# A change to a kernel

A Trainium2 kernel in raw Bass. Each change is traced through the code before it is run; then its result is given, and at the end why.

## The inputs

From the reference program:

~~~python
kernel_name = 'mk_perceiver_d2_seqx_r4_52f1ef'
~~~

The reference program's inputs, by name, type and shape:

~~~text
x: float32 [8, 64, 256]
ctx_1024: float32 [8, 1024, 256]
mask_BxSxS2_bk0: bool [8, 64, 1024]
L0_xattn_Wq: float32 [256, 256]
L0_xattn_Wkv: float32 [512, 256]
L0_xattn_Wo: float32 [256, 256]
L0_xattn_nbias: float32 [1]
L0_attn_W_B: float32 [256, 256]
L0_attn_b_B: float32 [256]
L0_attn_W_C: float32 [256, 256]
L0_attn_b_C: float32 [256]
L0_attn_W_dt1: float32 [256, 64]
L0_attn_b_dt1: float32 [64]
L0_attn_W_dt2: float32 [64, 256]
L0_attn_b_dt2: float32 [256]
L0_attn_omega_base: float32 [256]
L0_attn_D: float32 [256]
L0_attn_W_out: float32 [256, 256]
L0_attn_b_out: float32 [256]
L0_ffn_q_w: float32 [256, 256]
L0_ffn_q_b: float32 [256]
L0_ffn_k_w: float32 [256, 128]
L0_ffn_k_b: float32 [128]
L0_ffn_v_w: float32 [256, 128]
L0_ffn_v_b: float32 [128]
L0_ffn_o_w: float32 [256, 256]
L0_ffn_o_b: float32 [256]
L0_ffn_router_w: float32 [256, 8]
L0_ffn_router_b: float32 [8]
L0_ffn_w1: float32 [8, 256, 512]
L0_ffn_b1: float32 [8, 512]
L0_ffn_w2: float32 [8, 512, 256]
L0_ffn_b2: float32 [8, 256]
L1_xattn_w_q: float32 [256, 1024]
L1_xattn_w_k: float32 [256, 1024]
L1_xattn_w_v: float32 [256, 1024]
L1_xattn_w_o: float32 [1024, 256]
L1_attn_Wq: float32 [256, 512]
L1_attn_bq: float32 [512]
L1_attn_Wk: float32 [256, 512]
L1_attn_bk: float32 [512]
L1_attn_Wv: float32 [256, 512]
L1_attn_bv: float32 [512]
L1_attn_Wo: float32 [512, 256]
L1_attn_bo: float32 [256]
L1_attn_alpha: float32 [8, 64]
L1_attn_aug_param: float32 [1, 8, 64]
L1_attn_ln_scale: float32 [256]
L1_attn_ln_bias: float32 [256]
L1_ffn_Wg: float32 [256, 8]
L1_ffn_bg: float32 [8]
L1_ffn_W1: float32 [8, 256, 1024]
L1_ffn_b1: float32 [8, 1024]
L1_ffn_W2: float32 [8, 1024, 256]
L1_ffn_b2: float32 [8, 256]
~~~

## The kernel

This version passes the check below. Parts that the changes do not touch are left out, as marked.

~~~python
import concourse.bass as bass
from concourse import mybir
from contextlib import ExitStack
F32 = mybir.dt.float32
F32R = mybir.dt.float32r
BF16 = mybir.dt.bfloat16
U8 = mybir.dt.uint8
ALU = mybir.AluOpType
ACT = mybir.ActivationFunctionType
AX = mybir.AxisListType.X
P = 128
B, T, D = 8, 64, 256
NT = B * T
TT = NT // P
DC = D // P
S = 1024
KT = S // P
E = 8
# ... lines 19 to 35 left out
    def step(ins, wait=True):
# ... lines 37 to 41 left out
class Core:
    def __init__(self, nc, ctx):
        self.nc, self.ctx, self.sems = nc, ctx, []
        self.x = self.sb("resid", [P, TT, D])
        self.xn = self.sb("xn", [P, TT, D])
# ... lines 47 to 65 left out
    def warm(self, bank, count):
        for _ in range(count):
            self.nc.tensor.matmul(self.bank(bank)[:, 0:P], self.ident[:], self.ident[:], start=True, stop=True)
    def bank(self, i):
        return self.ps[i // 2][:, 512 * (i % 2):512 * (i % 2) + 512]
class Norm:
    def __init__(self, core, tag):
# ... lines 73 to 75 left out
        self.xn = core.sem(tag + "_xn_ready")
# ... lines 77 to 84 left out
    def vector_norm(self, eng, step, src, dst, eps, ready, first=0):
# ... lines 86 to 89 left out
        for j in range(TT):
            nc.vector.tensor_scalar(dst[:, j, :], src[:, j, :], c.meanvar[:, j, 0:1], c.rstd[:, j:j + 1],
                                    ALU.subtract, ALU.mult).then_inc(ready, 1)
# ... lines 93 to 99 left out
    def vector(self, eng, step, first=0):
        c, nc = self.c, self.c.nc
        self.vector_norm(eng, step, c.x, c.xn, LN_EPS, self.xn, first)
# ... lines 103 to 121 left out
    def tensor(self, eng, warm=12, between=0):
        c, nc = self.c, self.c.nc
        c.warm(7, warm)
        self.tensor_turn(eng)
        c.warm(7, between)
        eng.wait_ge(self.xnT, DC)
    def tensor_turn(self, eng):
        c, nc = self.c, self.c.nc
        for j in range(TT):
            eng.wait_ge(self.xn, j + 1)
            for k in range(DC):
                last = nc.tensor.transpose(c.bank(k)[:, j * P:(j + 1) * P], c.xn[:, j, k * P:(k + 1) * P],
                                           c.ident[:])
            last.then_inc(self.xnT_psum, 1)
def product3(nc, out, a, b, start, stop, skip=False):
    for n, (i, j) in enumerate(((0, 0), (0, 1), (1, 0))):
        last = nc.tensor.matmul(out, a[i], b[j], start=start and n == 0, stop=stop and n == 2,
                                skip_group_check=skip)
    return last
def xattn0(core, x_d, ctxT_d, maskT_d, wqT_d, wkvT_d, woT_d, nbias_d):
# ... lines 142 to 145 left out
    NU, NP = 4, 4
# ... lines 147 to 149 left out
    with ExitStack() as ctx:
# ... lines 151 to 173 left out
        pr = sb("pr", [P, NP, H * T])
# ... lines 175 to 244 left out
        def _(act):
# ... lines 246 to 281 left out
            def squares(n):
                act.wait_ge(u_ready, n + 1)
                if n >= NP:
                    act.wait_ge(pv, n - NP + 1)
                A.activation(pr[:, n % NP, :], u[:, n % NU, :], ACT.Square, bias=nb[:],
# ... lines 287 to 337 left out
        def _(dve):
            V = nc.vector
            step = stepper(dve, dve_step)
            def remainder_first(h, c):
                half = slice(512 * h, 512 * h + 512)
                dve.wait_ge(hi_ready, DC * h + c + 1)
                V.tensor_tensor(ctx_lo[0][:, c, half], ctxT[:, c, half], ctx_hi[0][:, c, half].bitcast(F32),
                                ALU.subtract).then_inc(lo_ready, 1)
            def remainder_weights(i):
                cols = slice(D * i, D * i + D)
                dve.wait_ge(w_hi, i + 1)
                V.tensor_tensor(wkv_lo[:, :, cols], wkv[:, :, cols], wkv_hi[:, :, cols].bitcast(F32), ALU.subtract
                                ).then_inc(w_lo, 1)
            def remainder(b, c):
                dve.wait_ge(hi_ready, split_count(b, c))
                V.tensor_tensor(ctx_lo[b % 2][:, c, :], ctxT[:, c, :], ctx_hi[b % 2][:, c, :].bitcast(F32),
                                ALU.subtract).then_inc(lo_ready, 1)
# ... lines 355 to 390 left out
            norm.vector_norm(dve, step, x, core.xn, LN_EPS, norm.xn)
# ... lines 392 to 418 left out
        def _(pe):
# ... lines 420 to 460 left out
            def outputs(n):
                b, k = n // KT, n % KT
                bank = core.bank(6 + b % 2)
                prob = pr[:, n % NP, :].rearrange("p (r c g t) -> p r c g t", r=RT, c=DC, g=2)
# ... lines 465 to 471 left out
                for c in range(DC):
                    for g in range(2):
                        col = T * (2 * c + g)
                        for j in range(4):
                            last = t.matmul(bank[32 * j:32 * j + 32, col:col + T], v[b % 2][:, k, 8 * c + 2 * j + g, :],
                                            prob[:, j, c, g, :], start=k == 0 and c == 0 and g == 0,
                                            stop=k == KT - 1, skip_group_check=True)
# ... lines 479 to 494 left out
            core.warm(7, 15)
# ... lines 496 to 532 left out
            core.warm(0, 7)
            project(TT - 1)
def log1p_factors():
# ... lines 536 to 542 left out
    pairs += [(-(p + q) / 2, -((p - q) / 2) ** 2) for p, q in zip(real[::2], real[1::2])]
    return float(poly.coef[-1]), pairs
def memory0(core, a):
# ... lines 546 to 550 left out
    with ExitStack() as ctx:
# ... lines 552 to 581 left out
        x, xn, xnT = core.x, core.xn, core.xnT
# ... lines 583 to 598 left out
        def _(pool):
# ... lines 600 to 615 left out
            pool.wait_ge(norm.xn, TT)
            step(g.tensor_tensor(base[:], xn[:], bc(skip[:], 1, TT), ALU.mult))
# ... lines 618 to 647 left out
        def _(dve):
# ... lines 649 to 660 left out
            def reduce(h):
                dve.wait_ge(phi_psum, h + 1)
                step(V.tensor_scalar(part(turns, h), sums(2, h), MAGIC, None, ALU.add))
                V.scalar_tensor_tensor(part(below, h), part(turns, h), MAGIC, sums(2, h), ALU.subtract, ALU.subtract
# ... lines 665 to 682 left out
            for h in range(HALVES):
                dve.wait_ge(b_psum, h + 1)
                step(V.tensor_tensor(part(content, h), sums(4, h), part(xn, h), ALU.mult), h == 1)
# ... lines 686 to 702 left out
        def _(pe):
# ... lines 704 to 706 left out
            def bias(bank, i):
                t.matmul(core.bank(bank), share[:], bc(rows[:, i, :], 1, 2), start=True,
                         stop=False, skip_group_check=True)
            def project(first, lhsT, w, j):
                for c in range(DC):
                    last = t.matmul(tile(first, j), lhsT[:, c, j * P:(j + 1) * P], w[:, c, :], start=False,
                                    stop=c == DC - 1, skip_group_check=True)
# ... lines 714 to 724 left out
            core.warm(7, 3)
# ... lines 726 to 775 left out
class Gate:
# ... lines 777 to 798 left out
    def vector(self, dve, step):
        V = self.c.nc.vector
# ... lines 801 to 807 left out
        V.tensor_tensor(p[:], p[:], bc(self.mx[:], 2, E), ALU.subtract).then_inc(self.shifted, 1)
# ... lines 809 to 842 left out
class Experts:
    LAG, RH, RG = 2, 4, 4
    def __init__(self, core, ctx, tag, gate, hidden, func, in_ready, in_count):
# ... lines 846 to 849 left out
        NF, HF = self.NF, self.NF // 2
# ... lines 851 to 895 left out
    def low(self, pool, e, i):
        raw, (hi, lo) = self.parts()[i]
        pool.wait_ge(self.hi[i], e + 1)
        self.c.nc.gpsimd.tensor_tensor(lo[:], raw[:], hi[:].bitcast(F32), ALU.subtract).then_inc(self.lo[i], 1)
# ... lines 900 to 912 left out
    def high(self, act, e, i):
        raw, (hi, _) = self.parts()[i]
        NF, HF = self.NF, self.HF
# ... lines 916 to 922 left out
    def scalar(self, act, inT):
        A, NF = self.c.nc.scalar, self.NF
# ... lines 925 to 946 left out
    def vector(self, dve, step, inT):
        V, x = self.c.nc.vector, self.c.x
        def low(e, f):
            dve.wait_ge(self.h_hi, self.NF * e + f + 1)
            V.tensor_tensor(self.hp[1][:, f % self.RG, :], self.h[:, f % self.RH, :],
                            self.hp[0][:, f % self.RG, :].bitcast(F32), ALU.subtract).then_inc(self.h_lo, 1)
# ... lines 953 to 965 left out
        V.tensor_tensor(self.inp[1][:], inT[:], self.inp[0][:].bitcast(F32), ALU.subtract).then_inc(self.in_lo, 1)
# ... lines 967 to 1034 left out
class Mixture:
    def __init__(self, core, ctx, tag, top, hidden, func, scale, in_ready, weights):
# ... lines 1037 to 1039 left out
        self.experts = Experts(core, ctx, tag, self.gate, hidden, func, in_ready, DC)
        self.pool_step, self.dve_step = core.sem(tag + "_pool_step"), core.sem(tag + "_dve_step")
    def prepare_sync(self, sp):
        self.gate.sync(sp, self.rw, self.rb)
        self.experts.sync_first(sp, self.w1, self.b1, self.w2, self.b2)
    def prepare_gpsimd(self, pool):
        self.gate.gpsimd(stepper(pool, self.pool_step))
        self.experts.gpsimd_first(pool)
    def prepare_scalar(self, act):
        self.experts.scalar_first(act)
    def run(self, inT, norm, finished):
        with self.c.nc.Block() as block:
            @block.sync
            def _(sp):
                self.experts.sync(sp, self.w1, self.w2)
            @block.gpsimd
            def _(pool):
                self.c.nc.clear_and_free_semaphores(finished)
                self.experts.gpsimd(pool)
            @block.scalar
            def _(act):
                if norm:
                    norm.scalar(act)
                self.experts.scalar(act, inT)
            @block.vector
            def _(dve):
# ... lines 1066 to 1068 left out
                self.experts.vector(dve, step, inT)
            @block.tensor
            def _(pe):
# ... lines 1072 to 1074 left out
                self.experts.tensor(pe)
                self.c.warm(0, 5)
def ffn0(core, a):
# ... lines 1078 to 1084 left out
    with ExitStack() as ctx:
# ... lines 1086 to 1091 left out
        x, xn, xnT = core.x, core.xn, core.xnT
        with ExitStack() as inner:
# ... lines 1094 to 1128 left out
            def _(pool):
# ... lines 1130 to 1144 left out
                pool.wait_ge(norm.xn, TT)
                g.tensor_tensor(x[:], x[:], xn[:], ALU.add).then_inc(x_hs, 1)
                mixture.prepare_gpsimd(pool)
            @block.scalar
            def _(act):
# ... lines 1150 to 1191 left out
                for j in range(TT):
# ... lines 1193 to 1197 left out
                    mixture.experts.high(act, 0, (0, 2, 1, 3)[j])
# ... lines 1199 to 1202 left out
            def _(dve):
# ... lines 1204 to 1208 left out
                def shifted(j):
# ... lines 1210 to 1212 left out
                    V.tensor_tensor(pr[:, j, :, :], sp, bc(mx[:, j, :], 2, T), ALU.subtract
# ... lines 1214 to 1323 left out
def xattn1(core, a, finished, early):
# ... lines 1325 to 1327 left out
    NG = HP // 2
    x, xn, xnT = core.x, core.xn, core.xnT
    with ExitStack() as ctx:
# ... lines 1331 to 1341 left out
        pr = [xn[:].rearrange("p j d -> p (j d)"), xnT[:].rearrange("p c n -> p (c n)")]
# ... lines 1343 to 1358 left out
        def dve_queries(dve, b, half):
            cols = slice(HALF * P * half, HALF * P * (half + 1))
            dve.wait_ge(qb_hi, 2 * b + half + 3)
            nc.vector.tensor_tensor(qb[1][:, :, cols], queries_of(b, half), qb[0][:, :, cols].bitcast(F32),
                                    ALU.subtract).then_inc(qb_lo, 1)
        def pool_features(pool, b):
            hi, lo = cT[b % 2]
            for i in range(4):
                c, cols = i // 2, slice(S // 2 * (i % 2), S // 2 * (i % 2 + 1))
                pool.wait_ge(t_hi, 2 * b + c + 1)
                nc.gpsimd.tensor_tensor(lo[:, c, cols], rawT[:, c, cols], hi[:, c, cols].bitcast(F32),
                                        ALU.subtract).then_inc(t_lo, 1)
# ... lines 1371 to 1401 left out
        with ExitStack() as inner:
# ... lines 1403 to 1491 left out
            def _(pool):
                nc.clear_and_free_semaphores(finished)
                for i in range(4):
                    pool.wait_ge(wk_hi, i + 1)
                    ps = slice(2 * i, 2 * i + 2)
                    nc.gpsimd.tensor_tensor(wk2[1][:, ps, :], wk[:, ps, :], wk2[0][:, ps, :].bitcast(F32),
                                            ALU.subtract).then_inc(wk_lo, 1)
                pool_features(pool, 0)
                early.gpsimd()
                def keys(b, c):
                    for i in range(2):
                        ks, cols = slice(KM // 2 * i, KM // 2 * (i + 1)), slice(c * P, c * P + P)
                        pool.wait_ge(n_hi, 2 * b + c + 1)
                        nc.gpsimd.tensor_tensor(cN[1][:, ks, cols], raw[:, ks, cols], cN[0][:, ks, cols].bitcast(F32),
                                                ALU.subtract).then_inc(n_lo, 1)
# ... lines 1507 to 1515 left out
                nc.gpsimd.tensor_tensor(wo2[1], wo, wo2[0].bitcast(F32), ALU.subtract).then_inc(wo_lo, 1)
# ... lines 1517 to 1629 left out
            def _(dve):
# ... lines 1631 to 1636 left out
                def low(n):
                    dve.wait_ge(hi_ready, n + 1)
                    nc.vector.tensor_tensor(moved(pT_lo, n), moved(pT_lo, n).bitcast(F32), moved(pT_hi, n).bitcast(F32),
                                            ALU.subtract).then_inc(lo_dve, 1)
                def rest(p):
                    dve.wait_ge(oT_act, p + 1)
                    nc.vector.tensor_tensor(o2[1][:, p % 4, :], core.bank(p % 4), o2[0][:, p % 4, :].bitcast(F32), ALU.subtract
                                            ).then_inc(oT_dve, 1)
                def query(p):
                    dve.wait_ge(q_hi, p + 1)
                    nc.vector.tensor_tensor(q2[1][p // 4][:, p % 4, :], core.bank(2 + p % 2),
                                            q2[0][p // 4][:, p % 4, :].bitcast(F32), ALU.subtract).then_inc(q_lo, 1)
# ... lines 1649 to 1652 left out
                def first_queries(i):
                    dve.wait_ge(qb_hi, i + 1)
                    nc.vector.tensor_tensor(qb[1][:, :, quarter(i)], qc[:, :, 0, quarter(i)],
                                            qb[0][:, :, quarter(i)].bitcast(F32), ALU.subtract).then_inc(qb_lo, 1)
# ... lines 1657 to 1717 left out
            def _(pe):
# ... lines 1719 to 1831 left out
                core.warm(0, 5)
def attn1(core, a, mixture, finished):
# ... lines 1834 to 1838 left out
    x, xn, xnT = core.x, core.xn, core.xnT
    with ExitStack() as ctx:
# ... lines 1841 to 1886 left out
        def _(pool):
# ... lines 1888 to 1909 left out
            pool.wait_ge(norm.xn, TT)
# ... lines 1911 to 1938 left out
        def _(dve):
# ... lines 1940 to 1953 left out
            V.tensor_tensor(at[:], lg, bc(mx[:], 2, H), ALU.subtract).then_inc(shifted, 1)
# ... lines 1955 to 1976 left out
            for j in range(TT):
                step(V.scalar_tensor_tensor(y[:, j, :], Y(j), core.meanvar[:, j, 0:1], lns[:], ALU.subtract, ALU.mult),
# ... lines 1979 to 1990 left out
        def _(pe):
# ... lines 1992 to 2003 left out
            pe.wait_ge(k_in, 16)
            pe.wait_ge(const, 4)
            def sums(c):
                pe.wait_ge(prod_ready, c + 1)
                for j in range(TT):
                    last = t.matmul(core.bank(0)[:, j * H:(j + 1) * H], prod[:, c, j * P:(j + 1) * P], sel[:, c, :],
                                    start=c == j == 0, stop=c == HC - 1, skip_group_check=True)
                return last
            def row(c):
                pe.wait_ge(atT_ready, 1)
                t.matmul(core.bank(2 + c), selT[:, c, :], atT[:], start=True, stop=True).then_inc(row_psum, 1)
            for c in range(HC):
                project(wk, 4, k_psum, prod_ready, c, c + 1)
                if c >= 1:
                    sums(c - 1)
            sums(HC - 1).then_inc(s_psum, 1)
            pe.wait_ge(v_in, 16)
            project(wv, 6, v_psum, v_ready, 0, 1)
            pe.wait_ge(at_ready, 1)
            for j in range(TT):
                last = t.transpose(core.bank(1)[0:H, j * P:(j + 1) * P], at[:, j, :], core.ident[:])
            last.then_inc(atT_psum, 1)
            project(wv, 6, v_psum, v_ready, 1, 2)
            row(0)
            row(1)
            project(wv, 6, v_psum, v_ready, 2, 3)
            row(2)
            project(wv, 6, v_psum, v_ready, 3, 4)
            row(3)
            pe.wait_ge(o_in, 16)
            pe.wait_ge(end_in, 48)
            pe.wait_ge(v_ready, HC)
            for j in range(TT):
                t.matmul(Y(j), share[:], bo[:], start=True, stop=False, skip_group_check=True)
            for c in range(HC):
                if c < HC - 1:
                    pe.wait_ge(o_ready, c + 1)
                else:
                    pe.wait_ge(last_ready, 1)
                for j in range(TT):
                    last = t.matmul(Y(j), prod[:, c, j * P:(j + 1) * P], wo[:, c, :], start=False, stop=c == HC - 1,
                                    skip_group_check=True)
                    if c == HC - 1:
                        last.then_inc(y_psum, 1)
            core.warm(2, 18)
            for j in range(TT):
                pe.wait_ge(x_out, j + 1)
# ... lines 2051 to 2056 stand in the diff
    def __init__(self, core, tag, w1_d):
        self.c, self.w1_d = core, w1_d
        self.w1 = core.sb(tag + "_w1_0", [P, DC, 8 * P])
        self.zero = core.sb(tag + "_zero", [P, D])
        self.y_rows = core.nc.dram_tensor(tag + "_y_rows", (self.SLOTS, D), F32).ap()
        self.x_rows = core.nc.dram_tensor(tag + "_x_rows", (self.SLOTS, D), F32).ap()
        sem = lambda name: core.sem(tag + "_" + name)
        self.w1_in, self.zeroed, self.zero_out = sem("w1_0_in"), sem("zeroed"), sem("zero_out")
    def gpsimd(self):
        self.c.nc.gpsimd.memset(self.zero[:], 0.0).then_inc(self.zeroed, 1)
    def sync(self, sp):
        sp.dma_start(self.w1[:], self.w1_d[0, :, :].rearrange("(c p) f -> p c f", p=P)).then_inc(self.w1_in, 16)
        sp.wait_ge(self.zeroed, 1)
        first = self.SLOTS - self.DIRECT * P
        sp.dma_start(self.y_rows[first:, :].rearrange("(i p) d -> p i d", p=P),
                     bc(self.zero[:], 1, self.DIRECT)).then_inc(self.zero_out, 16)
        sp.dma_start(self.x_rows[4 * P:, :].rearrange("(i p) d -> p i d", p=P),
                     bc(self.zero[:], 1, self.SLOTS // P - 4)).then_inc(self.zero_out, 16)
    ZEROS = 32
class Routed:
    RING = 8
    EARLY = 6
    BS = 64
    def __init__(self, core, ctx, tag, weights, norm, out_d, early):
        self.c, self.tag, self.norm, self.out_d, self.early = core, tag, norm, out_d, early
        self.rw_d, self.rb_d, self.w1_d, self.b1_d, self.w2_d, self.b2_d = weights
        self.F = 8 * P
        self.NF = self.F // P
        self.EXTRA = (NT - 1) // self.BS
        self.NB = E + self.EXTRA
        self.NP = (self.NB + 1) // 2
        self.NG = (self.NP + 1) // 2
        sb = lambda name, shape, dt=F32: core.sb(tag + name, shape, dt, ctx)
        self.w1 = [early.w1] + [sb(f"_w1_{i}", [P, DC, self.F]) for i in range(1, self.EARLY)]
        self.w2 = [sb(f"_w2_{i}", [P, self.NF, D]) for i in range(self.EARLY)]
        self.b1 = [sb(f"_b1_{i}", [P, self.F]) for i in range(self.EARLY // 2 - 1)]
        self.rw, self.rb = sb("_gate_w", [P, DC, E]), sb("_gate_b", [P, E])
        self.slots = sb("_slots", [P, 4 * P])
        self.rows = sb("_rows", [P, self.NP])
        self.order, self.first = sb("_order", [P, E]), sb("_first", [P, E])
        self.steps, self.index = sb("_steps", [P, self.EXTRA]), sb("_index", [P, self.EXTRA])
        self.tri, self.one = sb("_tri", [P, P], BF16), sb("_one", [P, P], BF16)
        self.eye, self.ones = sb("_eye", [P, P], BF16), sb("_ones", [P, P])
        sem = lambda name: core.sem(tag + "_" + name)
        self.gate_in, self.b_in, self.const = sem("gate_in"), sem("b_in"), sem("const")
        self.pool_step = sem("pool_step")
        self.w1_in = [early.w1_in] + [sem(f"w1_{i}_in") for i in range(1, self.RING)]
        self.w2_in = [sem(f"w2_{i}_in") for i in range(self.RING)]
        self.b1_in = [sem(f"b1_{i}_in") for i in range(self.RING // 2)]
    def load_w1(self, sp, k, e):
        one = slice(e, e + 1) if isinstance(e, int) else bass.ds(e, 1)
        i = k % self.RING
        sp.dma_start(self.w1[i][:], self.w1_d[one, :, :].rearrange("o (c p) f -> (o p) c f", p=P)
                     ).then_inc(self.w1_in[i], 16)
    def load_w2(self, sp, k, e):
        one = slice(e, e + 1) if isinstance(e, int) else bass.ds(e, 1)
        i = k % self.RING
        sp.dma_start(self.w2[i][:], self.w2_d[one, :, :].rearrange("o (f p) d -> (o p) f d", p=P)
                     ).then_inc(self.w2_in[i], 16)
    def load_b1(self, sp, k, e):
        one = slice(e, e + 1) if isinstance(e, int) else bass.ds(e, 1)
        p, first = k // 2, self.BS * (k % 2)
        i = p % (self.RING // 2)
        if k == self.NB - 1:
            for half in range(2):
                cols = slice(self.F // 2 * half, self.F // 2 * (half + 1))
                sp.dma_start(self.b1[i][self.BS * half:self.BS * (half + 1), 0:self.F // 2],
                             self.b1_d[one, cols].rearrange("o f -> (o f)").partition_broadcast(self.BS)
                             ).then_inc(self.b1_in[i], 16)
            return
        sp.dma_start(self.b1[i][first:first + self.BS, :],
                     self.b1_d[one, :].rearrange("o f -> (o f)").partition_broadcast(self.BS)
                     ).then_inc(self.b1_in[i], 16)
    def blocks(self, p):
        return [k for k in (2 * p, 2 * p + 1) if k < self.NB]
    def prepare_sync(self, sp):
        sp.dma_start(self.rw[:], self.rw_d.rearrange("(c p) e -> p c e", p=P)).then_inc(self.gate_in, 16)
        sp.dma_start(self.rb[:], self.rb_d.partition_broadcast(P)).then_inc(self.gate_in, 16)
        for k in range(self.EARLY):
            if k > 0:
                self.load_w1(sp, k, k)
            if k < self.EARLY - 2:
                self.load_b1(sp, k, k)
            self.load_w2(sp, k, k)
    CONSTANTS = 10
    def prepare_gpsimd(self, pool):
# ... lines 2143 to 2146 left out
        step(g.iota(self.rows[:], [[P, self.NP]], base=0, channel_multiplier=1, **exact))
# ... lines 2148 to 2159 left out
        last = self.NP - 1
# ... lines 2161 to 2163 left out
    def run(self):
        core, nc, norm, tag = self.c, self.c.nc, self.norm, self.tag
        x, xn, xnT = core.x, core.xn, core.xnT
        NP, NG, NF, RING, EXTRA, BS = self.NP, self.NG, self.NF, self.RING, self.EXTRA, self.BS
        NCH = 2 * NP - 1
        RP = RING // 2
        alone = lambda p: p == NP - 1
        steps = lambda p: [n for n in (2 * p, 2 * p + 1) if n < NCH]
        with ExitStack() as ctx:
            sb = lambda name, shape, dt=F32: core.sb(tag + name, shape, dt, ctx)
            sem = lambda name: core.sem(tag + "_" + name)
            late = range(self.EARLY, RING)
            self.w1 += [sb(f"_w1_{i}", [P, DC, self.F]) for i in late]
            self.w2 += [sb(f"_w2_{i}", [P, NF, D]) for i in late]
            self.b1 += [sb(f"_b1_{i}", [P, self.F]) for i in range(len(self.b1), RP)]
            self.b2 = sb("_b2", [E, D])
            xs = [sb("_x_" + n, [P, TT, D], F32R) for n in ("hi", "lo")]
            lg, ex = sb("_lg", [P, TT, E]), sb("_ex", [P, TT, E])
            mx, sm, top = sb("_mx", [P, TT]), sb("_sm", [P, TT]), sb("_top", [P, TT])
            cand, best = sb("_cand", [P, TT, E]), sb("_best", [P, TT])
            mine = sb("_mine", [P, TT, E], BF16)
            mineT = sb("_mineT", [E, NT])
            more, extra = sb("_more", [P, E, EXTRA]), sb("_extra", [P, E])
            last_x, first_x, jump = sb("_last_x", [P, E]), sb("_first_x", [P, E]), sb("_jump", [P, E])
            over, place = sb("_over", [P, TT, E]), sb("_place", [P, TT])
            slot = sb("_slot", [P, TT])
            before, owner = sb("_before", [P, EXTRA, E]), sb("_owner", [P, EXTRA])
            expert = sb("_expert", [P, EXTRA], mybir.dt.int32)
            perm = [sb(f"_perm{i}", [P, TT, 2 * P], F32R) for i in range(2)]
            permT = [sb(f"_permT{i}", [P, NT], F32R) for i in range(2)]
            diag, slotrow = sb("_diag", [P, TT, P]), sb("_slotrow", [P, NT])
            xg = [sb(f"_xg{i}", [P, DC, 2 * P]) for i in range(2)]
            h = [sb(f"_h{i}", [P, 4 * P]) for i in range(2)]
            hT = [sb(f"_hT{i}", [P, 4, P]) for i in range(2)]
            y = [[sb(f"_y{i}_{n}", [P, D], F32R) for n in ("hi", "lo")] for i in range(2)]
            whole = [xnT[:, i, 0:D] for i in range(2)]
            back, place32 = xn, sb("_place32", [P, TT], mybir.dt.uint32)
            early, VIA = self.early, NP - self.early.DIRECT
            place_ready, y_out, y_back = sem("place_ready"), [sem("y_out_even"), sem("y_out_odd")], [sem(f"y_back_{i}") for i in range(2)]
            xr = [xnT[:, :, D:NT], sb("_xr", [P, 2, D])[:]]
            x_put, x_in = sem("x_put"), [sem(f"x_in_{i}") for i in range(2)]
            dve_step = sem("dve_step")
            shift = sb("_shift", [P, TT])
            shift_ready, colsum, totals = sem("shift_ready"), sem("colsum"), sem("totals")
            xs_hi, xs_lo = sem("xs_hi"), sem("xs_lo")
            logits, shifted, exped, mine_ready = sem("logits"), sem("shifted"), sem("exped"), sem("mine_ready")
            counts, mineT_psum, mineT_ready = sem("counts"), sem("mineT_psum"), sem("mineT_ready")
            expert_ready, diag_ready = sem("expert_ready"), sem("diag_ready")
            row_psum, row_ready = sem("row_psum"), sem("row_ready")
            perm_ready, permT_ready = sem("perm_ready"), sem("permT_ready")
            g_psum, xg_ready, h_psum, h_biased = sem("g_psum"), sem("xg_ready"), sem("h_psum"), sem("h_biased")
            h_ready, hT_psum, hT_ready, y_psum = sem("h_ready"), sem("hT_psum"), sem("hT_ready"), sem("y_psum")
            y_hi, y_lo, placed = sem("y_hi"), sem("y_lo"), sem("placed")
            x_out, stored, x_via = sem("x_out"), sem("stored"), sem("x_via")
            gather_bank, y_bank, route_bank, sums_bank = core.bank(0), core.bank(1), core.bank(7), core.bank(3)
            h_bank = lambda n: core.bank(2 + n % 2)
            hT_bank = lambda n: core.bank(4 if n % 2 == 0 else 7)
            acc = lambda j: core.bank(5 + j // 2)[:, D * (j % 2):D * (j % 2) + D]
# ... lines 2222 to 2237 stand in the diff
                        self.load_w1(sp, k, k)
                    self.load_b1(sp, k, k)
                    if k >= self.EARLY:
# ... lines 2241 to 2248 stand in the diff
                    sp.dma_start(rows[:, 2 * i:2 * i + 2, :], x[:, 2 * i:2 * i + 2, :]).then_inc(stored, 16)
                sp.wait_ge(stored, 32)
            @block.gpsimd
# ... lines 2252 to 2259 stand in the diff
                for j in range(TT):
                    g.indirect_dma_start(early.x_rows, rows(j), xn[:, j, :], None).then_inc(x_put, 16)
                pool.wait_ge(x_put, 16 * TT)
                pool.wait_ge(g_psum, 1)
                for i in range(2):
                    g.dma_start(xr[i], early.x_rows[2 * P * (i + 2):2 * P * (i + 3), :].rearrange("(i p) d -> p i d", p=P)
                                ).then_inc(x_in[i], 16)
                for p in range(VIA):
                    pool.wait_ge(y_hi, p + 1)
                    g.dma_start(early.y_rows[P * p:P * p + P, :], whole[p % 2]).then_inc(y_out[p % 2], 16)
                for i in range(2):
                    pool.wait_ge(y_out[i], 16 * VIA // 2)
                pool.wait_ge(xs_lo, 1)
                for j in range(TT):
                    g.indirect_dma_start(back[:, j, :], None, early.y_rows, rows(j)).then_inc(y_back[j // 2], 16)
            @block.scalar
            def _(act):
                A = nc.scalar
                act.wait_ge(norm.xnT_psum, TT)
                A.copy(xnT[:, 0, :], core.bank(4)).then_inc(norm.xnT, 1)
                norm.scalar_std(act)
                A.copy(xnT[:, 1, :], core.bank(5)).then_inc(norm.xnT, 1)
                act.wait_ge(shift_ready, 1)
                for j in range(TT):
                    A.activation(xn[:, j, :], x[:, j, :], ACT.Identity, bias=shift[:, j:j + 1],
                                 scale=core.rstd[:, j:j + 1]).then_inc(norm.xn, 1)
                act.wait_ge(norm.xn, TT)
                A.copy(xs[0][:], xn[:]).then_inc(xs_hi, 1)
                act.wait_ge(shifted, 1)
                A.activation(ex[:], lg[:], ACT.Exp).then_inc(exped, 1)
                act.wait_ge(mineT_psum, 1)
                A.copy(mineT[:], y_bank[0:E, :]).then_inc(mineT_ready, 1)
                act.wait_ge(row_psum, 1)
                A.copy(slotrow[:], route_bank).then_inc(row_ready, 1)
                def turned(n):
                    act.wait_ge(hT_psum, n + 1)
                    if n >= 2:
                        act.wait_ge(y_psum, n - 1)
                    A.copy(hT[n % 2][:], hT_bank(n).rearrange("p (f n) -> p f n", f=4)).then_inc(hT_ready, 1)
                def high(p):
                    act.wait_ge(y_psum, min(2 * p + 2, NCH))
                    if p < VIA:
                        if p >= 2:
                            act.wait_ge(y_out[p % 2], 16 * (p // 2))
                        A.copy(whole[p % 2], y_bank[:, 0:D]).then_inc(y_hi, 1)
                        return
                    if p >= VIA + 2:
                        act.wait_ge(placed, p - VIA - 1)
                    A.copy(y[p % 2][0][:], y_bank[:, 0:D]).then_inc(y_hi, 1)
                for p in range(NP):
# ... lines 2310 to 2316 left out
                high(NP - 1)
            @block.vector
            def _(dve):
# ... lines 2320 to 2322 left out
                norm.vector_stats(step, x, TT)
                mean = core.meanvar[:, :, 0]
                V.tensor_scalar(core.vareps[:], core.meanvar[:, :, 1], LN_EPS, None, ALU.add).then_inc(norm.var, 1)
                dve.wait_ge(colsum, 1)
                step(V.tensor_tensor(over[:], bc(sums_bank[:, 0:E], 1, TT), bc(mean, 2, E), ALU.mult))
                norm.vector_rstd(dve, step)
                V.scalar_tensor_tensor(shift[:], mean, -1.0, core.rstd[:], ALU.mult, ALU.mult).then_inc(shift_ready, 1)
                dve.wait_ge(self.const, self.CONSTANTS)
                dve.wait_ge(self.gate_in, 32)
                dve.wait_ge(logits, 1)
                step(V.tensor_tensor(lg[:], by_expert(slice(0, TT * E)), over[:], ALU.subtract))
                step(V.tensor_tensor(lg[:], lg[:], bc(core.rstd[:], 2, E), ALU.mult))
                step(V.tensor_tensor(lg[:], lg[:], bc(self.rb[:], 1, TT), ALU.add))
                step(V.reduce_max(mx[:], lg[:], AX))
                V.tensor_tensor(lg[:], lg[:], bc(mx[:], 2, E), ALU.subtract).then_inc(shifted, 1)
                dve.wait_ge(shifted, 1)
                step(V.scalar_tensor_tensor(cand[:], lg[:], 0.0, bc(self.order[:], 1, TT), ALU.is_ge, ALU.mult))
                step(V.tensor_reduce(best[:], cand[:], AX, ALU.min))
                V.tensor_tensor(mine[:], bc(self.order[:], 1, TT), bc(best[:], 2, E),
                                ALU.is_equal).then_inc(mine_ready, 1)
                dve.wait_ge(totals, 1)
                rank, total = by_expert(slice(32, 64)), sums_bank[:, E:2 * E]
                step(V.tensor_tensor(more[:], bc(total, 2, EXTRA), bc(self.steps[:], 1, E), ALU.is_gt))
                step(V.reduce_sum(extra[:], more[:], AX))
                step(V.tensor_tensor_scan(last_x[:], self.ones[:, 0:E], extra[:], 0.0, ALU.mult, ALU.add))
                step(V.tensor_tensor(first_x[:], last_x[:], extra[:], ALU.subtract))
                step(V.scalar_tensor_tensor(jump[:], first_x[:], float(BS), self.first[:], ALU.mult, ALU.add))
                dve.wait_ge(counts, 1)
                step(V.scalar_tensor_tensor(over[:], rank, float(BS), bc(jump[:], 1, TT), ALU.is_ge, ALU.mult))
                step(V.tensor_tensor(over[:], over[:], rank, ALU.add))
                dve.wait_ge(mine_ready, 1)
                step(V.tensor_tensor(over[:], over[:], mine[:], ALU.mult))
                step(V.reduce_sum(place[:], over[:], AX))
                step(V.tensor_scalar(best[:], best[:], float(BS), float(E * BS), ALU.mult, ALU.add))
                step(V.tensor_tensor(slot[:], best[:], place[:], ALU.add))
                def gathered(g):
                    dve.wait_ge(g_psum, g + 1)
                    if g >= 2:
                        dve.wait_ge(h_psum, 4 * (g - 1))
                    V.tensor_copy(xg[g % 2][:], gather_bank.rearrange("p (c n) -> p c n", c=DC)).then_inc(xg_ready, 1)
                def scatter_map(k):
                    if k >= VIA + 2:
                        dve.wait_ge(placed, k - VIA - 1)
                    V.tensor_scalar(permT[k % 2][:], slotrow[:], self.rows[:, k:k + 1], None,
                                    ALU.is_equal).then_inc(permT_ready, 1)
                def gather_map(g):
                    for j in range(TT):
# ... lines 2370 to 2375 stand in the diff
                V.tensor_copy(place32[:], slot[:]).then_inc(place_ready, 1)
                step(V.tensor_tensor(before[:], bc(last_x[:], 1, EXTRA), bc(self.index[:], 2, E), ALU.is_le))
                step(V.reduce_sum(owner[:], before[:], AX))
                V.tensor_scalar(expert[:], owner[:], float(E - 1), None, ALU.min).then_inc(expert_ready, 1)
                dve.wait_ge(exped, 1)
                step(V.reduce_sum(sm[:], ex[:], AX), False)
                step(V.reduce_max(top[:], ex[:], AX))
                step(V.reciprocal(sm[:], sm[:]))
                step(V.tensor_tensor(top[:], top[:], sm[:], ALU.mult))
                gathered(0)
                gather_map(1)
                dve.wait_ge(row_ready, 1)
                for k in range(VIA, NP):
                    scatter_map(k)
                def biased(n):
                    p, i = n // 2, n % 2
                    dve.wait_ge(h_psum, n + 1)
                    if i == 0:
                        dve.wait_ge(self.b1_in[p % RP], 32 * (p // RP) + 32)
                    if n >= 2:
                        dve.wait_ge(hT_psum, n - 1)
                    V.tensor_tensor(h[n % 2][:], h_bank(n), self.b1[p % RP][:, 4 * P * i:4 * P * i + 4 * P], ALU.add
                                    ).then_inc(h_biased, 1)
                def low(p):
                    dve.wait_ge(y_hi, p + 1)
                    V.tensor_tensor(y[p % 2][1][:], y_bank[:, 0:D], y[p % 2][0][:].bitcast(F32), ALU.subtract
                                    ).then_inc(y_lo, 1)
                for p in range(NP):
                    for n in steps(p):
                        biased(n)
                    if p > VIA:
                        low(p - 1)
                    if p % 2 == 0 and p // 2 + 1 < NG:
                        gathered(p // 2 + 1)
                low(NP - 1)
                for j in range(TT):
                    if j % 2 == 0:
                        dve.wait_ge(y_back[j // 2], 32)
                    V.scalar_tensor_tensor(x[:, j, :], back[:, j, :], top[:, j:j + 1], x[:, j, :], ALU.mult,
                                           ALU.add).then_inc(x_via, 1)
                dve.wait_ge(x_via, TT)
                dve.wait_ge(placed, NP - VIA)
                for j in range(TT):
                    V.scalar_tensor_tensor(x[:, j, :], acc(j), top[:, j:j + 1], x[:, j, :], ALU.mult,
                                           ALU.add).then_inc(x_out, 1)
            @block.tensor
            def _(pe):
                t = nc.tensor
                pe.wait_ge(self.gate_in, 32)
                pe.wait_ge(self.const, self.CONSTANTS)
                for c in range(DC):
                    last = t.matmul(sums_bank[:, 0:E], self.ones[:], self.rw[:, c, :], start=c == 0,
                                    stop=c == DC - 1)
                last.then_inc(colsum, 1)
                core.warm(2, 2)
                for c in range(DC):
                    pe.wait_ge(norm.xnT, c + 1)
                    for j in range(TT):
# ... lines 2434 to 2440 stand in the diff
                                    stop=i == TT - 1)
                last.then_inc(totals, 1)
                for j in range(TT):
                    for i in range(j + 1):
                        last = t.matmul(route_bank[:, 32 + j * E:32 + (j + 1) * E], self.tri[:] if i == j else self.one[:],
                                 mine[:, i, :], start=i == 0, stop=i == j)
                        if i == j == TT - 1:
                            last.then_inc(counts, 1)
# ... lines 2449 to 2465 stand in the diff
                    pe.wait_ge(xg_ready, g)
                    for c in range(DC):
                        for i in range(2):
                            last = t.transpose(gather_bank[:, 2 * P * c + P * i:2 * P * c + P * i + P],
                                               xr[g - 2][:, i, c * P:(c + 1) * P], core.ident[:])
                    last.then_inc(g_psum, 1)
                def hidden(n):
                    p, i = n // 2, n % 2
                    if i == 0:
                        pe.wait_ge(xg_ready, p // 2 + 1)
                        for k in self.blocks(p):
                            pe.wait_ge(self.w1_in[k % RING], 16 * (k // RING) + 16)
                    if n >= 2:
                        pe.wait_ge(h_biased, n - 1)
                    for c in range(DC):
                        for side in range(2):
                            k, part = (2 * p, side) if alone(p) else (2 * p + side, i)
                            first, at = P * (p % 2) + BS * (k % 2), BS * side
                            last = t.matmul(h_bank(n)[at:at + BS, :], xg[(p // 2) % 2][:, c, first:first + BS],
                                            self.w1[k % RING][:, c, 4 * P * part:4 * P * part + 4 * P], start=c == 0,
                                            stop=c == DC - 1)
                    last.then_inc(h_psum, 1)
                def turn(n):
                    pe.wait_ge(h_ready, n + 1)
                    if n == 1:
                        pe.wait_ge(row_ready, 1)
                    if n >= 2:
                        pe.wait_ge(hT_ready, n - 1)
                    for f in range(4):
                        last = t.transpose(hT_bank(n)[:, P * f:P * f + P], h[n % 2][:, f * P:(f + 1) * P], core.ident[:])
                    last.then_inc(hT_psum, 1)
                def output(n):
                    p, i = n // 2, n % 2
                    pe.wait_ge(hT_ready, n + 1)
                    if i == 0:
                        for k in self.blocks(p):
                            pe.wait_ge(self.w2_in[k % RING], 16 * (k // RING) + 16)
                        if 1 <= p <= VIA:
                            pe.wait_ge(y_hi, p)
                        if p > VIA:
                            pe.wait_ge(y_lo, p - VIA)
                    for f in range(4):
                        for side in range(2):
                            k, part = (2 * p, side) if alone(p) else (2 * p + side, i)
                            at = BS * side
                            last = t.matmul(y_bank[at:at + BS, 0:D], hT[n % 2][:, f, at:at + BS],
                                            self.w2[k % RING][:, 4 * part + f, :], start=i == 0 and f == 0,
                                            stop=(i == 1 or alone(p)) and f == 3)
                    last.then_inc(y_psum, 1)
                def scatter(k):
                    pe.wait_ge(permT_ready, k - VIA + 1)
                    pe.wait_ge(y_lo, k - VIA + 1)
                    for j in range(TT):
                        for i in range(2):
                            last = t.matmul(acc(j), permT[k % 2][:, j * P:(j + 1) * P], y[k % 2][i][:],
# ... lines 2521 to 2527 stand in the diff
                    last = t.matmul(route_bank[:, j * P:(j + 1) * P], self.ones[:], diag[:, j, :], start=True, stop=True)
                last.then_inc(row_psum, 1)
                for p in range(NP):
                    for n in steps(p):
                        hidden(n)
                    if p == 0:
                        gather(1)
                    else:
                        for n in steps(p - 1):
                            output(n)
                    for n in steps(p):
                        turn(n)
                    if p > VIA:
                        scatter(p - 1)
                    if p >= 2 and p % 2 == 0 and p // 2 + 1 < NG:
                        gather_rows(p // 2 + 1)
                for n in steps(NP - 1):
                    output(n)
                pe.wait_ge(mineT_ready, 1)
                pe.wait_ge(self.b_in, 16)
                for j in range(TT):
                    t.matmul(acc(j), mineT[:, j * P:(j + 1) * P], self.b2[:], start=False, stop=False,
                             skip_group_check=True)
                scatter(NP - 1)
def attn1_ffn1(core, a, out, early, finished):
    with ExitStack() as ctx:
        norm = Norm(core, "j")
        mixture = Routed(core, ctx, "k", [a["L1_ffn_" + n] for n in ("Wg", "bg", "W1", "b1", "W2", "b2")], norm, out,
                         early)
        attn1(core, a, mixture, finished)
        mixture.run()
def program(nc, a, out):
    with ExitStack() as ctx:
        core = Core(nc, ctx)
        xattn0(core, a["x"], a["ctxT"], a["maskT"], a["L0_xattn_Wq"], a["L0_xattn_Wkv"], a["L0_xattn_Wo"],
               a["L0_xattn_nbias"])
        memory0(core, a)
        ffn0(core, a)
        finished = core.retire_sems()
        early = Ahead(core, "k", a["L1_ffn_W1"])
        xattn1(core, a, finished, early)
        kept = (early.w1_in, early.zeroed, early.zero_out)
        finished = [s for s in core.retire_sems() if s not in kept]
        attn1_ffn1(core, a, out, early, finished)
def layout(inputs):
    import numpy as np
    a = {k: np.asarray(v) for k, v in inputs.items()}
# ... lines 2575 to 2600 left out
~~~

## The check

Each version is built for the chip and then run in the instruction-level simulator with its race detector on. The run must end, and the outputs must be finite and agree with the reference within bounds. A version can fail by a data race, a semaphore race, a deadlock, NaN or inf, wrong values, a read of memory that it has not written, or a refusal by the build. The simulator fills memory that was never written with NaN and refuses most reads of bytes that still belong to an earlier tile. The race detector takes semaphore waits and drains, with what follows from them, as order. Queue order serves between TensorE's matmuls and transposes, except in the row-tile case below; on another engine it does not order a compute instruction's write after an earlier compute instruction's read, whatever the distance. It also counts as data races, when nothing orders them, two engines on one PSUM bank and 32-partition quadrant, reads included; two matmuls from different row tiles of one tiling mode into one bank and quadrant; and two Pool instructions in which different Q7 cores both read or both write the same 16 partitions, the cores being counted from each operand's start partition. A wait on an engine's compute instruction covers its earlier compute instructions. Most reads of SBUF or PSUM bytes last written under another tensor's name are refused, padding included.

## Change 1, to the kernel above

~~~diff
--- before.py
+++ after.py
@@ -2051,6 +2051,7 @@
                 for k in range(DC):
                     last = t.transpose(core.bank(4 + k)[:, j * P:(j + 1) * P], x[:, j, k * P:(k + 1) * P], core.ident[:])
                 last.then_inc(mixture.norm.xnT_psum, 1)
+                core.warm(2, 2)
 class Ahead:
     SLOTS = 8 * P
     DIRECT = 2
@@ -2222,16 +2223,18 @@
             block = ctx.enter_context(nc.Block())
             @block.sync
             def _(sp):
-                def reload(p, experts):
+                def reload_w1(p):
                     sp.wait_ge(h_psum, 2 * (p - RP + 1))
-                    for k, e in zip(self.blocks(p), experts):
-                        self.load_w1(sp, k, e)
+                    for k in self.blocks(p):
+                        self.load_w1(sp, k, chosen[k - E])
+                def reload_b1(p):
                     sp.wait_ge(h_biased, 2 * (p - RP + 1))
-                    for k, e in zip(self.blocks(p), experts):
-                        self.load_b1(sp, k, e)
+                    for k in self.blocks(p):
+                        self.load_b1(sp, k, chosen[k - E])
+                def reload_w2(p):
                     sp.wait_ge(y_psum, 2 * (p - RP + 1))
-                    for k, e in zip(self.blocks(p), experts):
-                        self.load_w2(sp, k, e)
+                    for k in self.blocks(p):
+                        self.load_w2(sp, k, chosen[k - E])
                 sp.dma_start(self.b2[:], self.b2_d).then_inc(self.b_in, 16)
                 for k in range(self.EARLY - 2, RING):
                     if k >= self.EARLY:
@@ -2241,8 +2244,13 @@
                         self.load_w2(sp, k, k)
                 sp.wait_ge(expert_ready, 1)
                 chosen = [sp.value_load(expert[0:1, i:i + 1], min_val=0, max_val=E - 1) for i in range(EXTRA)]
-                for p in range(E // 2, NP):
-                    reload(p, chosen[2 * p - E:2 * p - E + 2])
+                reload_w1(E // 2)
+                reload_b1(E // 2)
+                for p in range(E // 2 + 1, NP):
+                    reload_w1(p)
+                    reload_w2(p - 1)
+                    reload_b1(p)
+                reload_w2(NP - 1)
                 rows = self.out_d.rearrange("(j p) d -> p j d", p=P)
                 for i in range(2):
                     sp.wait_ge(x_out, 2 * i + 2)
@@ -2252,8 +2260,6 @@
             def _(pool):
                 g = nc.gpsimd
                 rows = lambda j: bass.IndirectOffsetOnAxis(ap=place32[:, j:j + 1], axis=0)
-                pool.wait_ge(xs_hi, 1)
-                g.tensor_tensor(xs[1][:], xn[:], xs[0][:].bitcast(F32), ALU.subtract).then_inc(xs_lo, 1)
                 pool.wait_ge(place_ready, 1)
                 pool.wait_ge(early.zero_out, early.ZEROS)
                 pool.wait_ge(norm.xn, TT)
@@ -2370,6 +2376,8 @@
                         V.tensor_scalar(perm[g][:, j, :], self.slots[:, 2 * P * g:2 * P * g + 2 * P],
                                         slot[:, j:j + 1], None, ALU.is_equal).then_inc(perm_ready, 1)
                 gather_map(0)
+                dve.wait_ge(xs_hi, 1)
+                V.tensor_tensor(xs[1][:], xn[:], xs[0][:].bitcast(F32), ALU.subtract).then_inc(xs_lo, 1)
                 for j in range(TT):
                     V.tensor_scalar(diag[:, j, :], core.ident[:], slot[:, j:j + 1], None,
                                     ALU.mult).then_inc(diag_ready, 1)
@@ -2434,7 +2442,7 @@
                         last = t.matmul(route_bank[:, j * E:(j + 1) * E], xnT[:, c, j * P:(j + 1) * P],
                                         self.rw[:, c, :], start=c == j == 0, stop=c == DC - 1, skip_group_check=True)
                 last.then_inc(logits, 1)
-                core.warm(2, 6)
+                core.warm(2, 10)
                 pe.wait_ge(mine_ready, 1)
                 for i in range(TT):
                     last = t.matmul(sums_bank[:, E:2 * E], self.one[:], mine[:, i, :], start=i == 0,
@@ -2449,17 +2457,20 @@
                 for j in range(TT):
                     last = t.matmul(y_bank[0:E, j * P:(j + 1) * P], mine[:, j, :], self.eye[:], start=True, stop=True)
                 last.then_inc(mineT_psum, 1)
-                core.warm(2, 14)
+                core.warm(2, 11)
                 def gather(g):
                     pe.wait_ge(perm_ready, TT * (g + 1))
                     if g >= 1:
                         pe.wait_ge(xg_ready, g)
-                    for c in range(DC):
-                        for j in range(TT):
-                            for i in range(2):
+                    for i in range(2):
+                        if i == 1:
+                            pe.wait_ge(xs_lo, 1)
+                        for c in range(DC):
+                            for j in range(TT):
                                 last = t.matmul(gather_bank[:, 2 * P * c:2 * P * c + 2 * P],
                                                 xs[i][:, j, c * P:(c + 1) * P], perm[g][:, j, :],
-                                                start=j == 0 and i == 0, stop=j == TT - 1 and i == 1)
+                                                start=i == c == j == 0, stop=j == TT - 1 and i == 1,
+                                                skip_group_check=True)
                     last.then_inc(g_psum, 1)
                 def gather_rows(g):
                     pe.wait_ge(x_in[g - 2], 16)
@@ -2521,7 +2532,6 @@
                                             start=k == VIA and i == 0 and j % 2 == 0, stop=k == NP - 1 and i == 1,
                                             skip_group_check=True)
                     last.then_inc(placed, 1)
-                pe.wait_ge(xs_lo, 1)
                 gather(0)
                 pe.wait_ge(diag_ready, TT)
                 for j in range(TT):
~~~

### Trace

1. The diff, hunk by hunk:
   - `attn1` PE: `core.warm(2, 2)` after each turn's increment, inside `for j`, bank 2.
   - SP `reload` split into `reload_w1`, `reload_b1`, `reload_w2`; buffers `w1`, `b1`, `w2`; semaphores `h_psum`, `h_biased`, `y_psum`.
   - SP calls reordered, `w2` one pair late.
   - Pool: the wait on `xs_hi` and the subtraction into `xs[1]` removed.
   - DVE: the same wait and subtraction added after `gather_map(0)`.
   - PE: warm counts on bank 2, 6 to 10 and 14 to 11.
   - PE `gather`: `i` outermost, `xs_lo` wait at `i == 1`, one `start` for bank 0.
   - PE: `pe.wait_ge(xs_lo, 1)` before `gather(0)` removed.

2. Constants: NT = 512, TT = 4, DC = 2, BS = 64, EXTRA = 511 // 64 = 7, NB = 15, NP = 8, NG = 4, RP = 4, NCH = 15, VIA = 8 - 2 = 6.

3. The added warm-up in `attn1`. Could another engine be on bank 2? The same queue already ran `core.warm(2, 18)` there, ahead of the `x_out` waits, and the printed PE lines put nothing else in bank 2 between the two. The x transposes go to banks 4 and 5. In the next block the first foreign access to bank 2 is `biased(0)`, behind `dve.wait_ge(h_psum, n + 1)`, and `hidden(0)` follows the warm-ups on PE. The changed counts 10 and 11 also precede `hidden(0)`. These three places close.

4. Reload indices. For p = 4, `blocks(4)` is [8, 9], using `chosen[0]` and `chosen[1]`; for p = 5, [10, 11]; for p = 7, [14], using `chosen[6]`, the last of seven. In bounds, and the same pairs as the old slices.

5. Are the slots free at each reload? `reload_w1(4)` waits `h_psum >= 2`: hidden(0) and hidden(1) have read slots 0 and 1. `reload_b1(4)` waits `h_biased >= 2`, covering biased 0 and 1 on `b1[0]`. `reload_w2(4)` waits `y_psum >= 2`, covering outputs 0 and 1. At p = 7 the waits are 8, 8, 8, for slot 6 and `b1[3]`; hidden(6), hidden(7) and their followers are counted. Each reader waited for the first load (16, or 32 for `b1_in`) before signalling, so the second increments cannot meet the first waits. Block 14 raises `b1_in[3]` by two times 16, giving the awaited 64.

6. Can the new SP order deadlock? The queue is w1(4), b1(4), w1(5), w2(4), b1(5), w1(6), w2(5), b1(6), w1(7), w2(6), b1(7), w2(7). PE needs w1(4) at hidden(8); SP has needed only `h_psum >= 2`. output(8) needs w2(4), behind w1(5) with `h_psum >= 4`, reached at p = 1. hidden(12) needs w1(6): `h_psum >= 6`, behind w2(4) at `y_psum >= 2` and b1(5) at `h_biased >= 4`, all met by p = 2. hidden(14) needs w1(7), behind w2(5) at `y_psum >= 4` and b1(6) at 6, all met by p = 3. output(14) needs w2(7): `y_psum >= 8`, met at p = 4. No cycle.

7. The moved subtraction on DVE. It reads `xn` and `xs[0]` after `dve.wait_ge(xs_hi, 1)`; ACT increments `xs_hi` after `act.wait_ge(norm.xn, TT)` and its copy, so both inputs are ordered for DVE. ACT needs only `shift_ready` and earlier values, so this wait does not block for ever. The output is float32r in SBUF, with two fp32 inputs starting at partition 0. Does Pool overwrite `xn` too early? Pool keeps `pool.wait_ge(xs_lo, 1)` before writing `back`, which is `xn`; this covers DVE's read and, through DVE's wait, ACT's read. The scatter only reads `xn`, behind its own `norm.xn` wait.

8. The new accumulation in bank 0. `start` is true at i = c = j = 0 only. The Trainium skill's PSUM page says that the first matmul's flag clears bits over the whole 2 KiB bank, and that a later unflagged matmul overwrites where the bit is clear. So c = 1, j = 0, i = 0 overwrites columns 256 to 511, and the remaining matmuls add. In `gather(1)` the start comes after `xg_ready >= 1`. The sums are the same two-part products, reordered.

9. The operands of `gather(0)` need their producers. Trip i = 0, c = 0, j = 0 reads `xs[0][:, 0, 0:128]` and `perm[0][:, 0, :]`. Its wait is `pe.wait_ge(perm_ready, 4)`. Who orders ACT's `A.copy(xs[0][:], xn[:]).then_inc(xs_hi, 1)` before that read? Formerly `xs_lo`, whose producer had waited for `xs_hi`, stood before the whole call. Now `xs_lo` is awaited only at i = 1, after eight matmuls on `xs[0]`.

10. Can `perm_ready` carry the order? DVE issues `gather_map(0)`, four increments, and only then executes `dve.wait_ge(xs_hi, 1)`. Apart from those on its own `dve_step`, its waits before the map after `shift_ready` are `const`, `gate_in`, `logits`, `shifted`, `totals`, `counts` and `mine_ready`. `logits`, `totals` and `counts` come from PE, `shifted` and `mine_ready` from DVE itself. `exped`, which ACT raises after `xs_hi`, is awaited later, following `expert_ready`. The left-out lines at the head of DVE, and those inside `vector_rstd`, precede the `shift_ready` increment; a wait there for the `xs` copy would deadlock the passing kernel, since the copy needs `shift_ready`.

11. Can another PE wait carry it? Before `gather(0)`, PE waits on `gate_in`, `const`, `norm.xnT` 1 and 2, and `mine_ready`. ACT's `xnT` copies precede the `xn` activations and the `xs[0]` copy. `mine_ready` depends on `logits` and DVE work only. `row_ready` and `mineT_ready` are awaited later. All PE lines between the `mineT_psum` increment and `gather(0)` are printed, and none names `xs_hi` or `norm.xn`.

12. Hence the ACT write of `xs[0]` and the PE reads of it have no ordering path. A long DVE chain may make the copy finish first in time, so values may well be right, but elapsed time is not order. The Trainium skill's overview states that engines run in parallel and synchronize only through semaphores.

13. Weighing: the reloads, bank 0 grouping, warm-ups and DVE subtraction all close. The missing order on `xs[0]` is present on every schedule and is met at the first matmul of `gather(0)`; a detector following semaphore order should report ACT's write against TensorE's read in SBUF, with a stale or unwritten read only a timing possibility. The forecast is a data race.

Verdict before the run: it fails with a data race (chance of passing: 4 in 100).

### Result

The version failed with a data race.

~~~text
RaceCondition: Single-core race (core 0)
READ(k_x_hi) without proper synchronization with prior op WRITE(k_x_hi) which is Activation instruction #607, but this READ is only synchronized with Activation instructions through #602.
Prior Instruction I-10734 : ACT TensorCopy wait:S[j_xn_ready]>=4 out=[dt.float32r@k_x_hi_set:[[1024, 128], [1, 1024]]] in=[dt.float32@xn_set:[[1024, 128], [1, 1024]]]  update:S[k_xs_hi]++1
Current Instruction I-11065 :  PE Matmult wait:S[k_perm_ready]>=4 out=[dt.float32@ps_set:[[4096, 128], [1, 256]]] in=[dt.float32r@k_perm0_set:[[1024, 128], [1, 256]], dt.float32r@k_x_hi_set:[[1024, 128], [1, 128]]] start_tensor_calc=True stop_tensor_calc=False tile_size=(128, 128) tile_position=(0, 0) 
~~~

## Trying a fix

Steps 9 to 12 found this fault: `k_x_hi` is `xs[0]`, written by Activation #607, and TensorE's read behind `k_perm_ready` >= 4 is ordered only through #602. TensorE needs its own wait on `xs_hi` before `gather(0)`; that also covers `gather(1)` and keeps the late `xs_lo` wait.

~~~diff
--- before.py
+++ after.py
@@ -2533,4 +2533,5 @@
                                             skip_group_check=True)
                     last.then_inc(placed, 1)
+                pe.wait_ge(xs_hi, 1)
                 gather(0)
                 pe.wait_ge(diag_ready, TT)
~~~

ACT raises `xs_hi` on the copy itself, so TensorE's reads now follow the write. The copy needs `norm.xn` and earlier values, none of which depends on `gather(0)`, so no cycle arises. The single increment serves DVE and TensorE alike. The remaining risk is a second fault hidden by the first, in the single `start` of bank 0 or the reordered reloads; both close on paper, so a pass is likely. Chance of passing: 93 in 100.

The patched version passed the check.

The pass confirms that one order was missing, and that the whole change, with the reordered reloads and the single `start` in bank 0, holds in the simulator; the patched version was not run on a chip. The patch cures the fault. It gives up only a start of `gather(0)` ahead of ACT's copy, which its data never allowed; the late `xs_lo` wait stays. No hunk was tested alone.

## Why change 1 failed

The rule that decides the case comes from the message and from the Trainium skill's overview: engines run in parallel and are ordered only by semaphores. Before the change, `pe.wait_ge(xs_lo, 1)` ahead of `gather(0)` protected the reads of `xs[0]`, because the producer of `xs_lo` had itself waited for `xs_hi`. A chip has the same missing order: if the copy is late, PE reads stale `xs[0]` (not run).

The trace in hindsight. The forecast was right. Steps 9 to 11 decided it.

Step 6, "SP has needed only `h_psum >= 2`", is false: `sp.wait_ge(expert_ready, 1)` stands before the reloads. Step 11, "`mine_ready` depends on `logits` and DVE work only", is false: DVE also waits for `const`, `gate_in` and `colsum` first. Neither alters the finding.

Step 10 rested partly on left-out lines and closed them by a deadlock argument; the message agrees with it, since it finds no order on the copy. The pass of the patched version settles, for the simulator, the doubts on reload order, bank 0 grouping and warm-ups.

To carry over. When a wait is moved later inside a consumer to let part of its work start early, list every buffer that the early part reads and check that a remaining wait, directly or through a chain of waits, or queue order where it serves, covers each one's producer, including producers formerly covered only through the moved wait.
